# A change to a kernel

A Trainium2 kernel in raw Bass. Each change is traced through the code before it is run; then its result is given, and at the end why.

## The inputs

The reference program's inputs, by name, type and shape:

~~~text
x: float32 [1354, 256]
adj: float32 [1354, 1354]
L0_gnn_Wq: float32 [256, 256]
L0_gnn_bq: float32 [256]
L0_gnn_Wk: float32 [256, 256]
L0_gnn_bk: float32 [256]
L0_gnn_Wv: float32 [256, 256]
L0_gnn_bv: float32 [256]
L1_gnn_W_sa: float32 [256, 256]
L1_gnn_a_sa: float32 [1, 512]
L1_gnn_W_gcnb: float32 [256, 256]
L1_gnn_b_gcnb: float32 [256]
L1_gnn_Wa: float32 [1, 512]
L1_gnn_ba: float32 [1]
L1_gnn_Wb: float32 [1, 512]
L1_gnn_bb: float32 [1]
L2_gnn_W: float32 [256, 256]
L2_gnn_b: float32 [256]
L3_gnn_W: float32 [256, 256]
L3_gnn_U: float32 [256, 256]
~~~

## The kernel

This version passes the check below. Parts that the changes do not touch are left out, as marked.

~~~python
from contextlib import ExitStack
import concourse.bass as bass
from concourse import mybir
ALU = mybir.AluOpType
ACT = mybir.ActivationFunctionType
AX_X = mybir.AxisListType.X
F32 = mybir.dt.float32
F32R = mybir.dt.float32r
BF16 = mybir.dt.bfloat16
P = 128
N = 1354
D = 256
C = D // P
NB = -(-N // P)
LAST = N - (NB - 1) * P
W = D + 2
WA = D + 4
BANK = 512
PER = BANK // P
NG = -(-NB // PER)
NT = NG * NB
CW = [min(BANK, N - g * BANK) for g in range(NG)]
LAG = 15
SLOTS = 15
SLOTS3 = 18
RING = 3
LEAD = 8
# ... lines 28 to 32 left out
def rows(b):
    return LAST if b == NB - 1 else P
def blocks(g):
# ... lines 36 to 41 stand in the diff
    def __init__(self, scores, shifts, moved, values, sums):
# ... lines 43 to 52 stand in the diff
ITEM_BANKS = [0, 1, 7] * 5 + [0, 1] + [2, 0, 1, 2, 0, 1, 2, 0]
def graph_layers_kernel(nc, x, adjT, wq, wk, wvT, wsa, wgcn, w2, w3, w3T, u3T, asa, cols, rws, eye, out):
    with ExitStack() as ctx:
        def sb(name, shape, dt=F32, home=ctx):
            return home.enter_context(nc.sbuf_tensor(name, shape, dt))
        def sem(name):
            return ctx.enter_context(nc.semaphore(name))
        def sems(name, n):
            return [sem(f"{name}{k}") for k in range(n)]
        def f(ap):
# ... lines 63 to 86 stand in the diff
        wb_hi, wb_lo = sb("wb_hi", [P, C, W], F32R), sb("wb_lo", [P, C, W], F32R)
        raw_a, raw_b = sb("raw_a", [P, C, WA]), sb("raw_b", [P, C, W])
        gram = sb("gram", [P, C, D])
        w3T_sb, u3T_sb = sb("w3T_sb", [P, C, D]), sb("u3T_sb", [P, C, D])
        rows_sb = sb("rows_sb", [P, 3 * D + 2])
        cols_sb = sb("cols_sb", [P, 6, C])
        ident = sb("ident", [P, P])
        z_buf = sb("z_buf", [P, 4, D])
        x_stats = sb("x_stats", [P, NB, 6])
        mr_all = sb("mr_all", [P, NB, 2])
# ... lines 97 to 100 left out
        ones = sb("ones", [P, P])
# ... lines 102 to 110 left out
        rs1 = sb("rs1", [P, NB])
        rsi = sb("rsi", [P, NB])
# ... lines 113 to 119 stand in the diff
        def staged(k):
            return s_sb[:, k, :].rearrange("p (c n) -> p c n", c=C)
        wq_sb, wk_sb = staged(11), staged(12)
# ... lines 123 to 129 stand in the diff
            return s_sb[0:rows(n % NB), n % SLOTS, 0:CW[n // NB]]
        def slot3(n):
            k = n % SLOTS3
            return (s_sb[:, k, :] if k < SLOTS else more[:, k - SLOTS, :])[0:rows(n % NB), 0:CW[n // NB]]
# ... lines 134 to 137 left out
        def adj_tile(n):
            gi, j = n // NB, n % NB
            return adjT_sb[0:rows(j), j, gi * BANK:gi * BANK + CW[gi]]
        def rows_b(j):
            return rows(j) + (1 if j == NB - 1 else 0)
        def adj_ring(t, n):
            return t[0:rows_b(n % NB), n % RING, 0:CW[n // NB]]
        def adj_tile_b(n):
# ... lines 146 to 157 stand in the diff
                                                                          "row_in"))
        wsa_in, wg_in, w2_in, w3_in, asa_in = (sem(n) for n in ("wsa_in", "wg_in", "w2_in", "w3_in", "asa_in"))
        x_in, a_in = sems("x_in", NG), sems("a_in", 6)
        out_sent, pads_set, consts_set, prep_v = sem("out_sent"), sem("pads_set"), sem("consts_set"), sem("prep_v")
        gq_mm, rcol_mm, bcol_mm, uw_mm, gram_mm = (sem(n) for n in ("gq_mm", "rcol_mm", "bcol_mm", "uw_mm", "gram_mm"))
        rcol_set, bqk_set, uw_set, gram_set, wlr_set, wext_set = (
            sem(n) for n in ("rcol_set", "bqk_set", "uw_set", "gram_set", "wlr_set", "wext_set"))
        whi, wlo = sems("whi", 7), sems("wlo", 7)
        st, mv, veps, rstd, ln = (sem(n) for n in ("st", "mv", "veps", "rstd", "ln"))
        zd, zt, hhi, hlo, h_set = (sem(n) for n in ("zd", "zt", "hhi", "hlo", "h_set"))
        x_add = sems("x_add", 4)
        t_mm, t_hi, t_lo = sems("t_mm", 2), sems("t_hi", 2), sems("t_lo", 2)
# ... lines 170 to 174 left out
        bv_add, rinv_set = sem("bv_add"), sems("rinv_set", 2)
        idle_set = sem("idle_set")
        nz_set, nz_sum, rdeg_set = sem("nz_set"), sem("nz_sum"), sem("rdeg_set")
        g_mm, ghi, glo, h_mm, h1hi, h1lo, sx_set = (
            sem(n) for n in ("g_mm", "ghi", "glo", "h_mm", "h1hi", "h1lo", "sx_set"))
        left_mm, left_set, half_add, row_hi, row_lo = (sem(n) for n in ("left_mm", "left_set", "half_add", "row_hi", "row_lo"))
        right_set, el_set, el_eps = sem("right_set"), sem("el_set"), sem("el_eps")
        ahi, alo, alo_odd, xb_mm, xa_mm = sem("ahi"), sem("alo"), sem("alo_odd"), sem("xb_mm"), sem("xa_mm")
        masked, ramp_done, e_hi, e_f, e_lo = (sem(n) for n in ("masked", "ramp_done", "e_hi", "e_f", "e_lo"))
        zz_set, zz_max, t2_set, ez_set, al_set, ral_set, t2_scaled = (
# ... lines 185 to 190 stand in the diff
                eng.wait_ge(s, value)
        def h_done(eng, layer, count):
# ... lines 193 to 199 stand in the diff
            return eng.matmul(out_ap, lhs[1], rhs[0], start=False, stop=last)
        block = ctx.enter_context(nc.Block())
        @block.sync
        def _(sp):
            def weight(dst, src, signal):
                sp.dma_start(dst, src.rearrange("(c p) n -> p c n", p=P)).then_inc(signal, 16)
            def x_part(b0, b1, signal):
                sp.dma_start(x_sb[:, b0:b1, :],
                             x[b0 * P:b1 * P, :].rearrange("(b p) d -> p b d", p=P)).then_inc(signal, 16)
# ... lines 209 to 243 left out
        def _(pool):
# ... lines 245 to 248 left out
            def norm(layer, gi):
                b0, b1 = blocks(gi)[0], last_of(gi)
                pool.wait_ge(veps, NG * layer + gi + 1)
                pool.tensor_tensor(mr_all[:, b0:b1, 1], mr_all[:, b0:b1, 1], mhalf[:, 0:1].broadcast_to((P, b1 - b0)),
                                   ALU.pow).then_inc(rstd, 1)
                pool.wait_ge(rstd, NG * layer + gi + 1)
                pool.tensor_tensor(mr_all[:, b0:b1, 0], mr_all[:, b0:b1, 0], mr_all[:, b0:b1, 1],
                                   ALU.mult).then_inc(ln, 1)
# ... lines 257 to 289 left out
            for k in range(LEAD, NT + LEAD):
# ... lines 291 to 294 left out
                if k == 35:
                    norm(2, 1)
            def plus_eye(b):
                r, n = rows(b), (b // PER) * NB + b
                pool.wait_ge(mask2, n + 1)
# ... lines 300 to 314 stand in the diff
                if j:
                    wait(pool, tot_add, 10 * gi + j - 1)
                    r = total[0:rows(j), gi % 2, 0:CW[gi]]
                    pool.tensor_tensor(r, r, slot3(n), ALU.add).then_inc(tot_add, 1)
            for n in range(NT):
                add_total(n)
        @block.scalar
        def _(act):
            def split(k, dst, src, scale=1.0):
# ... lines 324 to 344 stand in the diff
                        act.activation(dst, ps[:, bank, 0:CW[gi]], ACT.Copy, scale=TINY).then_inc(t_hi[a], 1)
                    else:
                        act.activation(dst, ps[:, bank, 0:CW[gi]], ACT.Identity, bias=bqk[:, m:m + 1]).then_inc(t_hi[a], 1)
            def values(b, a):
                bank = (B3 if a else B0).values[b % 2]
                act.wait_ge(v_mm[a], b + 1)
                dst = v3[0:rows(b), b, :] if a else v_hi[0:rows(b), b, 0:D]
                act.activation(dst, ps[0:rows(b), bank, 0:D], ACT.Copy).then_inc(vhi[a], 1)
# ... lines 353 to 416 left out
            for s in range(NB, NT + 13):
# ... lines 418 to 422 left out
                elif s < 27:
                    if s % 2:
                        nonzero((s - 13) // 2 + 4)
                    else:
                        degree((s - 13) // 2 + 4)
# ... lines 428 to 434 stand in the diff
                    g_hi(s - 38)
# ... lines 436 to 442 stand in the diff
            def adj_hi(n):
                wait(act, xb_mm, n - 2)
                if n == 0:
                    act.wait_ge(s_mm[0], NT)
                act.activation(adj_ring(at[0], n), adj_tile_b(n), ACT.Copy).then_inc(ahi, 1)
            def exp1(n):
                act.wait_ge(ramp_done, n + 1)
                wait(act, xa_mm, n - 2)
                j = n % NB
                act.wait_ge(right_set, j // PER + 1)
                bias = minus_r[0:rows(j), j:j + 1]
# ... lines 454 to 487 left out
            lay_left(1)
            z(8, 1)
# ... lines 490 to 500 stand in the diff
            g_hi(10)
            h1_hi(8)
# ... lines 503 to 510 left out
            for k in range(LEAD, NT + LEAD):
# ... lines 512 to 519 left out
                for gi in range(NG):
                    if k == NB * gi + 12:
                        gates_exp(gi)
                    if k == NB * gi + 14:
                        scale_b(gi)
# ... lines 525 to 581 stand in the diff
                    z(9, 3)
                    z(10, 3)
                if 6 <= s <= 8:
# ... lines 585 to 590 stand in the diff
                if s == 10:
                    values(9, 1)
                    values(10, 1)
            def exp3(n):
                gi, j = n // NB, n % NB
                act.wait_ge(s_sub[1], n + 1)
                if j == 0:
                    wait(act, tot_mm, gi - 1)
                    act.activation(total[0:rows(j), gi % 2, 0:CW[gi]], slot3(n), ACT.Exp, scale=-1.0 / TINY)
                act.activation(slot3(n), slot3(n), ACT.Exp, scale=-1.0 / TINY).then_inc(pf[1], 1)
# ... lines 601 to 603 left out
        def _(dve):
            def split_lo(k, dst, src, hi, scale=None):
                dve.wait_ge(whi[k], 1)
                if scale is None:
                    dve.tensor_tensor(dst, src, f(hi), ALU.subtract).then_inc(wlo[k], 1)
                else:
                    dve.scalar_tensor_tensor(out=dst, in0=src, scalar=scale, in1=f(hi), op0=ALU.mult,
                                             op1=ALU.subtract).then_inc(wlo[k], 1)
            def stats(b, layer):
                if layer:
                    dve.wait_ge(x_add[layer - 1], b + 1)
                    dve.wait_ge(zd, NB * (layer - 1) + b + 1)
                dve.bn_stats(x_stats[:, b, :], x_sb[:, b, :]).then_inc(st, 1)
            def aggr(b, layer):
                dve.wait_ge(st, NB * layer + b + 1)
                dve.bn_aggr(mr_all[:, b, :], x_stats[:, b, :]).then_inc(mv, 1)
                if b + 1 == last_of(b // PER):
                    g0 = b // PER * PER
                    dve.wait_ge(mv, NB * layer + b + 1)
                    dve.tensor_scalar(mr_all[:, g0:b + 1, 0], mr_all[:, g0:b + 1, 0], -1.0, None, ALU.mult)
                    dve.tensor_scalar(mr_all[:, g0:b + 1, 1], mr_all[:, g0:b + 1, 1], EPS, None, ALU.add).then_inc(veps, 1)
            def h_lo(b, layer):
                hi, lo = h_block(b, layer)
                dve.wait_ge(hhi, (NB if layer else 0) + b + 1)
# ... lines 628 to 634 stand in the diff
                        dve.scalar_tensor_tensor(out=tT[1][:, m, at_], in0=ps[:, bank, 0:CW[gi]], scalar=TINY,
                                                 in1=f(tT[0][:, m, at_]), op0=ALU.mult, op1=ALU.subtract).then_inc(
                                                     t_lo[a], 1)
                    else:
                        dve.scalar_tensor_tensor(out=tT[1][:, m, at_], in0=ps[:, bank, 0:CW[gi]], scalar=bqk[:, m:m + 1],
                                                 in1=f(tT[0][:, m, at_]), op0=ALU.add, op1=ALU.subtract).then_inc(
# ... lines 641 to 646 left out
            def add(n):
# ... lines 648 to 859 left out
            def join(gi):
                b0, b1 = blocks(gi)[0], last_of(gi)
                dve.wait_ge(xa_mm, NB * (gi + 1))
                dve.wait_ge(el_eps, gi + 1)
                banks = slice(XA_BANKS[0], XA_BANKS[0] + b1 - b0)
# ... lines 865 to 871 left out
                for b in blocks(gi):
                    r, bank, u = rows(b), XA_BANKS[b % PER], t2[0:rows(b), gi % 2, b % PER, :]
                    dve.wait_ge(t2_scaled, b + 1)
                    dve.scalar_tensor_tensor(out=u, in0=ps[0:r, bank, 0:D], scalar=sal[0:r, b:b + 1], in1=u, op0=ALU.mult,
                                             op1=ALU.add).then_inc(joined, 1)
            def add_gated(gi):
                for b in blocks(gi):
                    r = rows(b)
# ... lines 880 to 885 stand in the diff
                stats(b, 1)
            for b in blocks(2):
                aggr(b, 1)
# ... lines 889 to 911 left out
            for k in range(LEAD, NT + LEAD):
# ... lines 913 to 925 left out
                for gi in range(NG):
# ... lines 927 to 930 left out
                    if gi < 2 and k == NB * gi + 22:
                        for b in blocks(gi):
                            stats(b, 2)
# ... lines 934 to 991 stand in the diff
                for b in range(NB):
                    if (b // PER) * NB + b == n:
                        dve.wait_ge(eye_add, b + 1)
                if n >= SLOTS3:
                    k = n - SLOTS3
                    dve.wait_ge(w_set, k + 1)
                    wait(dve, tot_add, 10 * (k // NB) + k % NB)
# ... lines 999 to 1001 left out
            def times_s(n):
                dve.wait_ge(pf[1], n + 1)
                wait(dve, agg[1], n - 2)
                dve.tensor_tensor(ring(w_ring, n), slot3(n), adj_tile(n), ALU.mult).then_inc(w_set, 1)
            def out3(gi):
                dve.wait_ge(tot_mm, gi + 1)
                dve.wait_ge(agg[1], NB * (gi + 1))
                for b in blocks(gi):
                    r, bank = rows(b), B3.shifts[gi % 2]
                    dve.reciprocal(rinv[0:r, b:b + 1], ps[0:r, bank, b % PER:b % PER + 1]).then_inc(rinv_set[1], 1)
                for b in blocks(gi):
                    r, bank = rows(b), B3.sums[b % PER]
# ... lines 1014 to 1033 stand in the diff
            for s in range(NB, NT + LAG - 1):
                for gi in range(NG):
                    if s == NB * gi + 12:
# ... lines 1037 to 1049 left out
        def _(pe):
            def turn(b, layer):
                pe.wait_ge(zd, NB * layer + b + 1)
                if turned_before(b, layer):
                    h_done(pe, layer, turned_before(b, layer))
                for c in range(C):
                    ins = pe.transpose(turned(b, layer)[:, c, :], z_buf[:, b % 4, c * P:(c + 1) * P], ident[:, :])
                ins.then_inc(zt, 1)
            def weight_product(bank, lhsT, rhs):
                for m in range(C):
                    for c in range(C):
                        ins = pe.matmul(ps[:, bank, m * D:(m + 1) * D], lhsT[:, c, m * P:(m + 1) * P], rhs[:, c, :],
                                        start=(c == 0), stop=(c == C - 1))
                return ins
            def weight_column(bank, w, b):
                for m in range(C):
                    for c in range(C):
                        ins = pe.matmul(ps[:, bank, m:m + 1], w[:, c, m * P:(m + 1) * P], b[:, c:c + 1],
                                        start=(c == 0), stop=(c == C - 1))
                return ins
            def project(out_ap, b, layer, w, n):
                h = h_block(b, layer)
                for c in range(C):
# ... lines 1073 to 1081 stand in the diff
                bank = (B3 if a else B0).values[b % 2]
                h_done(pe, layer, b + 1)
                if a:
                    wait(pe, vhi[1], b - 1)
                else:
                    wait(pe, vlo, b - 1)
                n = D if a else W
                project(ps[0:rows(b), bank, 0:n], b, layer, (wb_hi, wb_lo), n).then_inc(v_mm[a], 1)
# ... lines 1090 to 1096 stand in the diff
                        ins = products(pe, ps[:, bank, 0:CW[gi]],
                                       (wa_hi[:, c, m * P:(m + 1) * P], wa_lo[:, c, m * P:(m + 1) * P]),
                                       (hT[0][:, c, at_], hT[1][:, c, at_]), c == 0, c == C - 1)
                    ins.then_inc(t_mm[a], 1)
            def score(n, a):
# ... lines 1102 to 1108 stand in the diff
                    ins = products(pe, ps[0:rows(j), banks.scores[n % 2], 0:CW[gi]],
                                   (hT[0][:, c, mine], hT[1][:, c, mine]), (tT[0][:, c, at_], tT[1][:, c, at_]),
                                   c == 0, c == C - 1)
                ins.then_inc(s_mm[a], 1)
            def turn_max(gi, a):
# ... lines 1114 to 1119 left out
                for b in blocks(gi):
                    k = b % PER
                    ins = pe.transpose(ps[:, bank, k * P:(k + 1) * P], m_sb[:, gi % 2, k * P:(k + 1) * P], ident[:, :])
# ... lines 1123 to 1291 left out
            project_h(9)
            aggregate_b(6)
# ... lines 1294 to 1383 stand in the diff
                pe.wait_ge(w_set, n + 1)
                if n == 0:
                    pe.wait_ge(vhi[1], NB)
                    h_done(pe, 3, NB)
                if n % NB == 0:
                    wait(pe, x_add[3], last_of(gi - 1) if gi else 0)
                for b in blocks(gi):
                    mine = slice((b % PER) * P, (b % PER) * P + rows(b))
                    ins = pe.matmul(ps[0:rows(b), B3.sums[b % PER], 0:D], w_ring[0:k, n % RING, mine], v3[0:k, j, :],
                                    start=(j == 0), stop=(j == NB - 1))
                ins.then_inc(agg[1], 1)
            def add_up(gi):
                pe.wait_ge(tot_add, 10 * (gi + 1))
                pe.wait_ge(s_sub[1], NB * (gi + 1))
                for b in blocks(gi):
                    k = b % PER
                    ins = pe.matmul(ps[0:rows(b), B3.shifts[gi % 2], k:k + 1],
                                    total[:, gi % 2, k * P:k * P + rows(b)], ones[:, 0:1], start=True, stop=True)
                ins.then_inc(tot_mm, 1)
            for s in range(NT + LAG):
                if 6 <= s <= 8:
                    turn(s + 2, 3)
# ... lines 1406 to 1416 stand in the diff
                    make_t(2, 1)
                if s == 10:
                    values(9, 1)
                    values(10, 1)
                for gi in range(NG):
                    if s == NB * gi + 11:
                        if gi < 2:
                            pe.wait_ge(t_lo[1], 2 * NG)
# ... lines 1425 to 1463 left out
~~~

## The check

Each version is built for the chip and then run in the instruction-level simulator with its race detector on. The run must end, and the outputs must be finite and agree with the reference within bounds. A version can fail by a data race, a semaphore race, a deadlock, NaN or inf, wrong values, a read of memory that it has not written, or a refusal by the build. The simulator fills memory that was never written with NaN and refuses most reads of bytes that still belong to an earlier tile.

## Change 1, to the kernel above

~~~diff
--- before.py
+++ after.py
@@ -36,6 +36,8 @@
     return range(g * PER, min((g + 1) * PER, NB))
 def last_of(g):
     return blocks(g)[-1] + 1
+def summed2(n):
+    return SUMS2.index(n) + 1
 def item_bank(kind, b):
     return ITEM_BANKS[ITEMS.index((kind, b))]
 class Banks:
@@ -43,10 +45,15 @@
         self.scores, self.shifts, self.moved, self.values, self.sums = scores, shifts, moved, values, sums
 B0 = Banks([0, 1], [2, 3], [3, 7], [6, 5], [4, 5, 6, 7])
 B3 = Banks([4, 5], [6, 7], [6, 7], [1, 2], [0, 1, 2, 3])
-TURNED = [[2, 4, 1, 0] + [2, 4] * 3 + [2], [3] * NB, [7, 3] * 3 + [7] * 5, [3, 4] * 4 + [3, 0, 3]]
+TURNED = {0: [2, 4, 1, 0] + [2, 4] * 3 + [2], 1: [3] * NB, 3: [4] * 4 + [3] * 4 + [3, 0, 3]}
+TURN_LAYERS = [0, 1, 3]
 XB_BANKS, XA_BANKS = [4, 5, 6, 7], [0, 1, 2, 3]
-P2_BANKS = [4, 5, 6]
-G2_BANKS = [[0, 1, 2, 3], [4, 5, 6, 7], [0, 1, 2]]
+G2_BANKS = [[4, 5, 6, 7], [0, 1, 2, 3], [5, 6, 7]]
+Y_BANKS = [4, 5, 4, 5, 0, 1, 0, 1, 0, 0, 0]
+P2_BANKS = [6, 7, 6, 7, 2, 3, 2, 3, 7, 7, 7]
+SUMS2 = (list(range(8)) + [NB + j for j in range(4)] + list(range(8, NB)) + [NB + j for j in range(4, NB)]
+         + [2 * NB + j for j in range(NB)])
+T3_BANKS = [[0, 1], [6, 7], [6, 7]]
 ITEMS = ([("g", b) for b in range(4)] + [("h", 0), ("h", 1), ("h", 2), ("g", 4), ("h", 3), ("g", 5), ("g", 6), ("left", 0), ("g", 7)]
          + [("h", b) for b in range(4, 8)] + [("left", 1)] + [("g", b) for b in range(8, NB)] + [("h", b) for b in range(8, NB)]
          + [("left", 2)])
@@ -63,24 +70,28 @@
             return ap.bitcast(F32)
         x_sb = sb("x_sb", [P, NB, D])
         adjT_sb = sb("adjT_sb", [P, NB, N])
-        big_hi, big_lo = sb("big_hi", [P, NB * W], F32R), sb("big_lo", [P, NB * W], F32R)
+        with ExitStack() as early:
+            big_hi, big_lo = sb("big_hi", [P, NB * W], F32R, early), sb("big_lo", [P, NB * W], F32R, early)
+        with ExitStack() as late:
+            v3 = sb("v3", [P, NB, D], F32, late)
+            w_ring = sb("w_ring", [P, RING, BANK], F32, late)
+            total = sb("total", [P, 2, BANK], F32, late)
+        sb("big_home", [P, 2 * NB * W])
         mid_hi = sb("mid_hi", [P, NB * C * P], F32R)
         with ExitStack() as early:
             mid_lo = sb("mid_lo", [P, NB * C * P], F32R, early)
         h_mid = sb("h_mid", [P, NB, C, P])
         with ExitStack() as early:
             p_hi, p_lo = sb("p_hi", [P, RING, BANK], F32R, early), sb("p_lo", [P, RING, BANK], F32R, early)
+        with ExitStack() as early:
+            more_masks = sb("more_masks", [P, 2 * RING, BANK], F32R, early)
         more = sb("more", [P, 2 * RING, BANK])
-        with ExitStack() as early:
-            v_hi, v_lo = sb("v_hi", [P, NB, W], F32R, early), sb("v_lo", [P, NB, W], F32R, early)
-        with ExitStack() as late:
-            v3 = sb("v3", [P, NB, D], F32, late)
-            w_ring = sb("w_ring", [P, RING, BANK], F32, late)
-            total = sb("total", [P, 2, BANK], F32, late)
-        sb("v_home", [P, 2 * NB * W])
+        v_hi, v_lo = sb("v_hi", [P, NB, W], F32R), sb("v_lo", [P, NB, W], F32R)
         with ExitStack() as early:
             asa_sb = sb("asa_sb", [P, 2, D], F32, early)
         nz = sb("nz", [P, N + 2], BF16)
+        with ExitStack() as early:
+            s_masks = sb("s_masks", [P, SLOTS, BANK], F32R, early)
         s_sb = sb("s_sb", [P, SLOTS, BANK])
         m_sb = sb("m_sb", [P, 2, BANK])
         wa_hi, wa_lo = sb("wa_hi", [P, C, WA], F32R), sb("wa_lo", [P, C, WA], F32R)
@@ -113,7 +124,9 @@
         sal = sb("sal", [P, NB])
         deg = sb("deg", [P, NB])
         rdeg = sb("rdeg", [P, NB])
-        hT = [t[:, 0:C * N].rearrange("p (c n) -> p c n", c=C) for t in (big_hi, big_lo)]
+        rb = sb("rb", [P, NB])
+        hT0 = [t[:, 0:C * N].rearrange("p (c n) -> p c n", c=C) for t in (big_hi, big_lo)]
+        hT3 = [t[:, :, :].rearrange("p b w -> p (b w)")[:, 0:C * N].rearrange("p (c n) -> p c n", c=C) for t in (v_hi, v_lo)]
         g = [t[:, :].rearrange("p (b w) -> p b w", w=W) for t in (big_hi, big_lo)]
         tT = [t[:, 0:C * N].rearrange("p (c n) -> p c n", c=C) for t in (mid_hi, mid_lo)]
         at = [t[:, 0:RING * BANK].rearrange("p (r n) -> p r n", r=RING) for t in (mid_hi, mid_lo)]
@@ -123,7 +136,8 @@
         bq_rep = s_sb[:, 14, 0:C * P].rearrange("p (c n) -> p c n", c=C)
         left = s_sb[:, 0:3, :]
         t2 = s_sb[:, 3:7, :].rearrange("p (u h) (b d) -> p u (h b) d", u=2, d=D)
-        vb = m_sb[:, :, :].rearrange("p u (h d) -> p (u h) d", d=D)
+        y_sb = [h_mid[:, k, :, :].rearrange("p c n -> p (c n)") for k in (2, 3, 4, 8)]
+        yT_ring = m_sb[:, :, :].rearrange("p u (h c n) -> p (u h) c n", h=2, c=C)
         bv_row, b2_row, g_row = rows_sb[:, 0:D], rows_sb[:, D:2 * D], rows_sb[:, 2 * D:]
         bq_col, bk_col = cols_sb[:, 0, :], cols_sb[:, 1, :]
         def slot(n):
@@ -146,12 +160,30 @@
             gi, j = n // NB, n % NB
             return adjT_sb[0:rows_b(j), j, gi * BANK:gi * BANK + CW[gi]]
         def mask_tile(n):
-            return (p_hi if n % 6 < 3 else p_lo)[0:rows(n % NB), n % 3, 0:CW[n // NB]]
+            if n < 6:
+                t = more_masks[:, n, :]
+            elif n < 8:
+                t = s_masks[:, n + 1, :]
+            elif n < 13:
+                t = mid_hi[:, (n - 8) * BANK:(n - 7) * BANK]
+            elif n < 19:
+                t = (p_hi if n < 16 else p_lo)[:, (n - 13) % RING, :]
+            elif n < 25:
+                t = s_masks[:, n - 10, :]
+            elif n < NT - 1:
+                t = s_masks[:, n - 25, :]
+            else:
+                t = more_masks[:, 0, :]
+            return t[0:rows(n % NB), 0:CW[n // NB]]
+        def yT(b):
+            return yT_ring[:, b % 4 if b < 8 else 2 + b % 2, :, :]
         def h_block(b, layer):
-            return [t[:, :, b * P:b * P + rows(b)] for t in hT]
+            return [t[:, :, b * P:b * P + rows(b)] for t in (hT3 if layer == 3 else hT0)]
         ps = ctx.enter_context(nc.psum_tensor("ps", [P, 8, BANK], F32))
         def turned(b, layer):
             return ps[:, TURNED[layer][b], 0:D].rearrange("p (c n) -> p c n", c=C)
+        def turns_before(layer):
+            return NB * TURN_LAYERS.index(layer)
         def turned_before(b, layer):
             return max((k + 1 for k in range(b) if TURNED[layer][k] == TURNED[layer][b]), default=0)
         cols_in, ident_in, w_in, wv_in, lw_in, row_in = (sem(n) for n in ("cols_in", "ident_in", "w_in", "wv_in", "lw_in",
@@ -185,6 +217,7 @@
             sem(n) for n in ("zz_set", "zz_max", "t2_set", "ez_set", "al_set", "ral_set", "t2_scaled"))
         rs_set, rsi_set, sal_set, joined, th_set = (sem(n) for n in ("rs_set", "rsi_set", "sal_set", "joined", "th_set"))
         p2_mm, h2hi, h2lo, mask2, agg2 = (sem(n) for n in ("p2_mm", "h2hi", "h2lo", "mask2", "agg2"))
+        rb_set, pre_add, y_set, y_turn, y_turned = (sem(n) for n in ("rb_set", "pre_add", "y_set", "y_turn", "y_turned"))
         eye_add, w_set, tot_add, tot_mm = sem("eye_add"), sem("w_set"), sem("tot_add"), sem("tot_mm")
         def wait(eng, s, value):
             if value > 0:
@@ -193,7 +226,7 @@
             if layer in (0, 3):
                 wait(eng, hlo, (NB if layer else 0) + count)
             else:
-                wait(eng, h_set, NB * (layer - 1) + count)
+                wait(eng, h_set, count)
         def products(eng, out_ap, lhs, rhs, first, last):
             eng.matmul(out_ap, lhs[0], rhs[0], start=first, stop=False)
             eng.matmul(out_ap, lhs[0], rhs[1], start=False, stop=False)
@@ -300,15 +333,10 @@
                 pool.tensor_tensor(adjT_sb[0:r, b, b * P:b * P + r], adjT_sb[0:r, b, b * P:b * P + r], ident[0:r, 0:r],
                                    ALU.add).then_inc(eye_add, 1)
             norm(2, 2)
-            for b in range(4):
+            for b in range(NB):
                 plus_eye(b)
-            norm(3, 0)
-            for b in range(4, 8):
-                plus_eye(b)
-            norm(3, 1)
-            for b in range(8, NB):
-                plus_eye(b)
-            norm(3, 2)
+            for gi in range(NG):
+                norm(3, gi)
             def add_total(n):
                 gi, j = n // NB, n % NB
                 pool.wait_ge(w_set, n + 1)
@@ -324,21 +352,30 @@
                 act.activation(dst, src, ACT.Copy, scale=scale).then_inc(whi[k], 1)
             def z(b, layer):
                 act.wait_ge(ln, NG * layer + b // PER + 1)
-                wait(act, zt, NB * layer + b - 3)
+                wait(act, zt, turns_before(layer) + b - 3)
                 act.activation(z_buf[:, b % 4, :], x_sb[:, b, :], ACT.Identity, bias=mr_all[:, b, 0:1],
                                scale=mr_all[:, b, 1:2]).then_inc(zd, 1)
-            def h_full(b, layer):
-                act.wait_ge(zt, NB * layer + b + 1)
-                if layer == 1 and b == 0:
+            def h_full(b):
+                act.wait_ge(zt, turns_before(1) + b + 1)
+                if b == 0:
                     act.wait_ge(s_mm[0], NT)
-                if layer == 2 and b == 0:
-                    act.wait_ge(xb_mm, NT)
-                act.activation(h_mid[:, b, :, 0:rows(b)], turned(b, layer)[:, :, 0:rows(b)], ACT.Relu).then_inc(h_set, 1)
+                act.activation(h_mid[:, b, :, 0:rows(b)], turned(b, 1)[:, :, 0:rows(b)], ACT.Relu).then_inc(h_set, 1)
+            def z2(b):
+                act.wait_ge(ln, NG * 2 + b // PER + 1)
+                wait(act, h2lo, b - 3)
+                act.activation(z_buf[:, b % 4, :], x_sb[:, b, :], ACT.Identity, bias=mr_all[:, b, 0:1],
+                               scale=mr_all[:, b, 1:2]).then_inc(zd, 1)
+            def h2_hi(b):
+                r = rows(b)
+                act.wait_ge(xb_mm, NT)
+                act.wait_ge(ln, NG * 2 + b // PER + 1)
+                act.activation(g[0][0:r, b, 0:D], x_sb[0:r, b, :], ACT.Relu, bias=mr_all[0:r, b, 0:1],
+                               scale=mr_all[0:r, b, 1:2]).then_inc(h2hi, 1)
             def h_hi(b, layer):
-                act.wait_ge(zt, NB * layer + b + 1)
+                act.wait_ge(zt, turns_before(layer) + b + 1)
                 act.activation(h_block(b, layer)[0], turned(b, layer)[:, :, 0:rows(b)], ACT.Relu).then_inc(hhi, 1)
             def t_hi_part(gi, a):
-                for m, bank in enumerate((B3 if a else B0).moved):
+                for m, bank in enumerate(T3_BANKS[gi] if a else B0.moved):
                     dst = tT[0][:, m, gi * BANK:gi * BANK + CW[gi]]
                     act.wait_ge(t_mm[a], 2 * gi + m + 1)
                     if a:
@@ -428,7 +465,7 @@
                 if 33 <= s < 37:
                     z(s - 33, 1)
                 if 36 <= s < 40:
-                    h_full(s - 36, 1)
+                    h_full(s - 36)
                 if s == 37:
                     g_row_hi()
                 if 38 <= s < 42:
@@ -436,7 +473,7 @@
                 if 39 <= s < 43:
                     z(s - 35, 1)
                 if 42 <= s < 46:
-                    h_full(s - 38, 1)
+                    h_full(s - 38)
                     h1_hi(s - 42)
                 if 44 <= s < 46:
                     g_hi(s - 40)
@@ -490,11 +527,11 @@
             z(9, 1)
             z(10, 1)
             adj_hi(3)
-            h_full(8, 1)
+            h_full(8)
             adj_hi(4)
-            h_full(9, 1)
+            h_full(9)
             g_hi(8)
-            h_full(10, 1)
+            h_full(10)
             exp1(0)
             g_hi(9)
             adj_hi(5)
@@ -525,57 +562,60 @@
                     if gi < 2 and k == NB * gi + 20:
                         tanh(gi)
                 if 27 <= k < 31:
-                    z(k - 27, 2)
-                if k in (33, 34, 36, 37):
-                    h_full((33, 34, 36, 37).index(k), 2)
-                if 36 <= k < 40:
-                    z(k - 32, 2)
+                    z2(k - 27)
+                if 33 <= k < 37:
+                    h2_hi(k - 33)
+                if 37 <= k < NT + LEAD:
+                    z2(k - 33)
+                    h2_hi(k - 33)
                 if k == 36:
                     act.wait_ge(uw_mm, 1)
-                    act.activation(gram[:, :, :], ps[:, 6, :].rearrange("p (c n) -> p c n", c=C),
+                    act.activation(gram[:, :, :], ps[:, 3, :].rearrange("p (c n) -> p c n", c=C),
                                    ACT.Copy).then_inc(uw_set, 1)
                 if k == 40:
                     act.wait_ge(gram_mm, 1)
-                    act.activation(gram[:, :, :], ps[:, 6, :].rearrange("p (c n) -> p c n", c=C),
+                    act.activation(gram[:, :, :], ps[:, 3, :].rearrange("p (c n) -> p c n", c=C),
                                    ACT.Copy).then_inc(gram_set, 1)
-            def values2(b):
-                act.wait_ge(p2_mm, b + 1)
-                act.wait_ge(xa_mm, NT)
-                act.activation(v_hi[0:rows(b), b, 0:D], ps[0:rows(b), P2_BANKS[b % 3], 0:D], ACT.Copy).then_inc(h2hi, 1)
-            h_full(4, 2)
-            h_full(5, 2)
-            values2(0)
-            values2(1)
+            def y_out(b):
+                act.wait_ge(rb_set, b // PER + 1)
+                wait(act, y_turn, b - 3)
+                r, bank = rows(b), G2_BANKS[b // PER][b % PER]
+                act.activation(y_sb[b % 4][0:r, :], ps[0:r, bank, 0:D], ACT.Copy).then_inc(y_set, 1)
+            def yT_out(b):
+                act.wait_ge(y_turn, b + 1)
+                wait(act, p2_mm, b - 3 if b < 8 else b - 1)
+                act.activation(yT(b), ps[:, Y_BANKS[b], 0:D].rearrange("p (c n) -> p c n", c=C), ACT.Copy).then_inc(y_turned, 1)
             tanh(2)
-            h_full(6, 2)
-            values2(2)
-            h_full(7, 2)
-            for b in range(3, 8):
-                values2(b)
-            z(8, 2)
-            z(9, 2)
-            z(10, 2)
-            for b in range(8, NB):
-                h_full(b, 2)
-            for b in range(8, NB):
-                values2(b)
             act.wait_ge(w3_in, 16)
             act.wait_ge(g_mm, NB)
             split(5, wb_hi[:, :, 0:D], raw_b[:, :, 0:D])
-            act.wait_ge(p2_mm, NB)
             act.wait_ge(gram_set, 1)
             split(6, wa_hi[:, :, 0:D], gram[:, :, :])
+            for b in range(8, NB):
+                z2(b)
+                h2_hi(b)
             for b in range(4):
+                y_out(b)
+            for b in range(4):
+                yT_out(b)
+            for b in range(4, 8):
+                y_out(b)
+            for b in range(4):
+                yT_out(b + 4)
                 z(b, 3)
-            for b in range(4):
-                h_hi(b, 3)
-            for b in range(4, 8):
-                z(b, 3)
+            h_hi(0, 3)
+            h_hi(1, 3)
+            z(4, 3)
+            h_hi(2, 3)
+            z(5, 3)
+            h_hi(3, 3)
+            z(6, 3)
+            z(7, 3)
+            for b in range(8, NB):
+                y_out(b)
             t_hi_part(0, 1)
-            for b in range(4, 8):
-                h_hi(b, 3)
             for s in range(NB):
-                if s == 3:
+                if s == 6:
                     t_hi_part(1, 1)
                 if s == 5:
                     z(8, 3)
@@ -585,6 +625,10 @@
                     h_hi(s + 2, 3)
                 if s < 8:
                     values(s, 1)
+                if s < 4:
+                    h_hi(s + 4, 3)
+                if s < 3:
+                    yT_out(s + 8)
                 if s == 9:
                     values(8, 1)
                     t_hi_part(2, 1)
@@ -628,7 +672,7 @@
                 dve.scalar_tensor_tensor(out=lo, in0=turned(b, layer)[:, :, 0:rows(b)], scalar=0.0, in1=f(hi), op0=ALU.max,
                                          op1=ALU.subtract).then_inc(hlo, 1)
             def t_lo_part(gi, a):
-                for m, bank in enumerate((B3 if a else B0).moved):
+                for m, bank in enumerate(T3_BANKS[gi] if a else B0.moved):
                     at_ = slice(gi * BANK, gi * BANK + CW[gi])
                     dve.wait_ge(t_hi[a], 2 * gi + m + 1)
                     if a:
@@ -880,6 +924,24 @@
                     dve.wait_ge(th_set, b + 1)
                     dve.scalar_tensor_tensor(out=x_sb[0:r, b, :], in0=t2[0:r, gi % 2, b % PER, :], scalar=0.5,
                                              in1=x_sb[0:r, b, :], op0=ALU.mult, op1=ALU.add).then_inc(x_add[1], 1)
+            def mask_2(n):
+                if 8 <= n < 13:
+                    dve.wait_ge(xb_mm, NT)
+                elif 13 <= n < 19:
+                    dve.wait_ge(xa_mm, NT)
+                elif n == NT - 1:
+                    dve.wait_ge(agg2, 1)
+                dve.tensor_scalar(mask_tile(n), adj_tile(n), 0.0, None, ALU.not_equal).then_inc(mask2, 1)
+            def h2_lo(b):
+                r = rows(b)
+                dve.wait_ge(zd, 2 * NB + b + 1)
+                dve.wait_ge(h2hi, b + 1)
+                if b == 0:
+                    dve.memset(f(g[0][:, :, D:D + 1]), 1.0)
+                    dve.memset(f(g[0][:, :, D + 1:W]), 0.0)
+                    dve.memset(f(g[1][:, :, D:W]), 0.0)
+                dve.scalar_tensor_tensor(out=g[1][0:r, b, 0:D], in0=z_buf[0:r, b % 4, :], scalar=0.0, in1=f(g[0][0:r, b, 0:D]),
+                                         op0=ALU.max, op1=ALU.subtract).then_inc(h2lo, 1)
             g_lo(6)
             add_out(2)
             for b in blocks(2):
@@ -934,58 +996,62 @@
                     if gi < 2 and k == NB * gi + 23:
                         for b in blocks(gi):
                             aggr(b, 2)
-            def values2_lo(b):
-                r, bank = rows(b), P2_BANKS[b % 3]
-                dve.wait_ge(h2hi, b + 1)
-                dve.tensor_tensor(v_lo[0:r, b, 0:D], ps[0:r, bank, 0:D], f(v_hi[0:r, b, 0:D]), ALU.subtract).then_inc(h2lo, 1)
-            def mask_2(n):
-                wait(dve, agg2, n - 5)
-                dve.wait_ge(xa_mm, NT)
-                dve.tensor_scalar(mask_tile(n), adj_tile(n), 0.0, None, ALU.not_equal).then_inc(mask2, 1)
-            def out2(gi):
-                dve.wait_ge(agg2, NB * (gi + 1))
-                for b in blocks(gi):
-                    r, bank = rows(b), G2_BANKS[gi][b % PER]
-                    dve.wait_ge(rdeg_set, 1)
-                    dve.scalar_tensor_tensor(out=x_sb[0:r, b, :], in0=ps[0:r, bank, 0:D], scalar=rdeg[0:r, b:b + 1],
-                                             in1=x_sb[0:r, b, :], op0=ALU.mult, op1=ALU.add).then_inc(x_add[2], 1)
+                if 14 <= k < 22:
+                    mask_2(k - 14)
+                if 34 <= k < NT + LEAD:
+                    h2_lo(k - 34)
+                if k == 39:
+                    mask_2(8)
+                    mask_2(9)
+                if k == 40:
+                    mask_2(10)
+                    mask_2(11)
+                    mask_2(12)
+            def count_b(gi):
+                b0, b1 = blocks(gi)[0], last_of(gi)
+                banks = slice(G2_BANKS[gi][0], G2_BANKS[gi][0] + b1 - b0)
+                dve.wait_ge(agg2, summed2(NB * gi + NB - 1))
+                dve.wait_ge(rdeg_set, 1)
+                dve.tensor_tensor(rb[:, b0:b1], ps[:, banks, D], rdeg[:, b0:b1], ALU.mult).then_inc(rb_set, 1)
+                dve.wait_ge(rb_set, gi + 1)
+                for b in blocks(gi):
+                    r = rows(b)
+                    dve.scalar_tensor_tensor(out=x_sb[0:r, b, :], in0=b2_row[0:r, :], scalar=rb[0:r, b:b + 1],
+                                             in1=x_sb[0:r, b, :], op0=ALU.mult, op1=ALU.add).then_inc(pre_add, 1)
+            def out2(b):
+                r = rows(b)
+                dve.wait_ge(p2_mm, b + 1)
+                dve.wait_ge(pre_add, b + 1)
+                dve.scalar_tensor_tensor(out=x_sb[0:r, b, :], in0=ps[0:r, P2_BANKS[b], 0:D], scalar=rdeg[0:r, b:b + 1],
+                                         in1=x_sb[0:r, b, :], op0=ALU.mult, op1=ALU.add).then_inc(x_add[2], 1)
+                stats(b, 3)
+                aggr(b, 3)
+            h2_lo(7)
             join(2)
-            values2_lo(0)
-            mask_2(0)
-            values2_lo(1)
+            mask_2(13)
+            mask_2(14)
             add_gated(2)
             for b in blocks(2):
                 stats(b, 2)
             for b in blocks(2):
                 aggr(b, 2)
-            mask_2(1)
-            for b in range(2, 6):
-                values2_lo(b)
-                mask_2(b)
-            values2_lo(6)
-            values2_lo(7)
-            mask_2(6)
-            mask_2(7)
+            for n in range(15, 19):
+                mask_2(n)
             for b in range(8, NB):
-                values2_lo(b)
-            for n in range(8, NT):
+                h2_lo(b)
+                mask_2(2 * b + 3)
+                mask_2(2 * b + 4)
+            for n in range(25, NT):
                 mask_2(n)
-                if n == 8:
-                    split_lo(5, wb_lo[:, :, 0:D], raw_b[:, :, 0:D], wb_hi[:, :, 0:D])
-                if n == 9:
-                    split_lo(6, wa_lo[:, :, 0:D], gram[:, :, :], wa_hi[:, :, 0:D])
-                if n == NB + 3:
-                    out2(0)
-                if NB + 4 <= n < NB + 8:
-                    stats(n - NB - 4, 3)
-                    aggr(n - NB - 4, 3)
-                if n == 2 * NB + 3:
-                    out2(1)
-                if 2 * NB + 4 <= n < 2 * NB + 8:
-                    h_lo(n - 2 * NB - 4, 3)
-                if 2 * NB + 4 <= n < 2 * NB + 8:
-                    stats(n - 2 * NB, 3)
-                    aggr(n - 2 * NB, 3)
+            split_lo(5, wb_lo[:, :, 0:D], raw_b[:, :, 0:D], wb_hi[:, :, 0:D])
+            split_lo(6, wa_lo[:, :, 0:D], gram[:, :, :], wa_hi[:, :, 0:D])
+            for gi in range(2):
+                count_b(gi)
+                for b in blocks(gi):
+                    out2(b)
+            for b in range(4):
+                h_lo(b, 3)
+            count_b(2)
             def add3(n):
                 gi, j = n // NB, n % NB
                 dve.wait_ge(s_mm[1], n + 1)
@@ -1014,20 +1080,17 @@
                     dve.wait_ge(rinv_set[1], b + 1)
                     dve.scalar_tensor_tensor(out=x_sb[0:r, b, :], in0=ps[0:r, bank, 0:D], scalar=rinv[0:r, b:b + 1],
                                              in1=x_sb[0:r, b, :], op0=ALU.mult, op1=ALU.add).then_inc(x_add[3], 1)
-            out2(2)
-            for b in blocks(2):
-                stats(b, 3)
-            for b in blocks(2):
-                aggr(b, 3)
             t_lo_part(0, 1)
-            for b in range(4, 8):
-                h_lo(b, 3)
             for s in range(NB):
+                if 1 <= s < 5:
+                    h_lo(s + 3, 3)
                 if 6 <= s <= 8:
                     h_lo(s + 2, 3)
                 add3(s)
                 running(s, 1, ALU.min)
-                if s == 3:
+                if 2 <= s < 5:
+                    out2(s + 6)
+                if s == 6:
                     t_lo_part(1, 1)
                 if s == 9:
                     t_lo_part(2, 1)
@@ -1073,9 +1136,9 @@
                     ins = products(pe, out_ap, (h[0][:, c, :], h[1][:, c, :]), (w[0][:, c, 0:n], w[1][:, c, 0:n]),
                                    c == 0, c == C - 1)
                 return ins
-            def project_full(out_ap, b, w, n, last=True):
+            def project_full(out_ap, b, w, n):
                 for c in range(C):
-                    ins = pe.matmul(out_ap, h_mid[:, b, c, 0:rows(b)], w[:, c, 0:n], start=(c == 0), stop=(last and c == C - 1))
+                    ins = pe.matmul(out_ap, h_mid[:, b, c, 0:rows(b)], w[:, c, 0:n], start=(c == 0), stop=(c == C - 1))
                 return ins
             def values(b, a):
                 layer = 3 if a else 0
@@ -1090,7 +1153,13 @@
             def make_t(gi, a):
                 layer = 3 if a else 0
                 h_done(pe, layer, last_of(gi))
-                for m, bank in enumerate((B3 if a else B0).moved):
+                if a and gi == 0:
+                    pe.wait_ge(y_turned, 8)
+                if a and gi == 1:
+                    pe.wait_ge(y_set, NB)
+                    pe.wait_ge(x_add[2], NB)
+                hT = hT3 if a else hT0
+                for m, bank in enumerate(T3_BANKS[gi] if a else B0.moved):
                     wait(pe, t_lo[a], 2 * (gi - 1) + m + 1)
                     at_ = slice(gi * BANK, gi * BANK + CW[gi])
                     for c in range(C):
@@ -1102,7 +1171,10 @@
                 gi, j = n // NB, n % NB
                 banks, layer = (B3, 3) if a else (B0, 0)
                 pe.wait_ge(t_lo[a], 2 * gi + 2)
-                h_done(pe, layer, max(j + 1, 8) if a else j + 1)
+                h_done(pe, layer, j + 1)
+                if a and n == 1:
+                    pe.wait_ge(y_set, 9)
+                hT = hT3 if a else hT0
                 wait(pe, s_add[a], n - 1)
                 at_, mine = slice(gi * BANK, gi * BANK + CW[gi]), slice(j * P, j * P + rows(j))
                 for c in range(C):
@@ -1294,90 +1366,83 @@
             project_h(10)
             lay_left(2)
             aggregate_b(7)
-            def project2(b):
-                bank = P2_BANKS[b % 3]
-                h_done(pe, 2, b + 1)
-                pe.wait_ge(w2_in, 16)
-                if b < 3:
-                    pe.wait_ge(t2_set, NB)
-                    if b == 2:
-                        pe.wait_ge(gram_set, 1)
-                else:
-                    pe.wait_ge(h2lo, b - 2)
-                out_ap = ps[0:rows(b), bank, 0:D]
-                project_full(out_ap, b, raw_a, D, last=False)
-                pe.matmul(out_ap, ones[0:1, 0:rows(b)], b2_row[0:1, :], start=False, stop=True).then_inc(p2_mm, 1)
             for k in range(LEAD, NT + LEAD):
                 if k < NT and k % NB:
                     aggregate_b(k)
                 aggregate_a(k - LEAD)
                 if k < NT and k % NB == 0:
                     aggregate_b(k)
-                if k == 32:
-                    turn(0, 2)
-                if k == 33:
-                    pe.wait_ge(joined, 8)
-                    turn(1, 2)
                 if k == 34:
                     pe.wait_ge(lw_in, 32)
-                    pe.wait_ge(t2_set, NB)
-                    weight_product(6, u3T_sb, w3T_sb).then_inc(uw_mm, 1)
-                if k in (35, 36):
-                    turn(k - 33, 2)
-                if k in (38, 39):
-                    project2(k - 38)
-                if k == 39:
+                    pe.wait_ge(joined, 8)
+                    weight_product(3, u3T_sb, w3T_sb).then_inc(uw_mm, 1)
+                if k == 38:
                     pe.wait_ge(uw_set, 1)
-                    weight_product(6, w3T_sb, gram).then_inc(gram_mm, 1)
-                if k == 38:
-                    turn(4, 2)
-                if k == 39:
-                    turn(5, 2)
+                    weight_product(3, w3T_sb, gram).then_inc(gram_mm, 1)
             def aggregate2(n):
                 gi, j = n // NB, n % NB
                 pe.wait_ge(mask2, n + 1)
                 pe.wait_ge(h2lo, j + 1)
-                if n == 0:
-                    pe.wait_ge(joined, NB)
-                    h_done(pe, 2, 6)
-                if n == NB:
-                    pe.wait_ge(h2lo, NB)
-                    h_done(pe, 2, NB)
-                if n == 2 * NB:
-                    pe.wait_ge(x_add[2], PER)
+                if j == 0:
+                    if gi == 0:
+                        pe.wait_ge(t2_set, NB)
+                    elif gi == 1:
+                        pe.wait_ge(joined, NB)
+                        pe.wait_ge(gram_set, 1)
+                    else:
+                        pe.wait_ge(y_turned, 4)
+                        pe.wait_ge(x_add[2], 4)
                 k, m = rows(j), mask_tile(n)
                 for b in blocks(gi):
                     mine = slice((b % PER) * P, (b % PER) * P + rows(b))
-                    out_ap = ps[0:rows(b), G2_BANKS[gi][b % PER], 0:D]
-                    pe.matmul(out_ap, m[:, mine], v_hi[0:k, j, 0:D], start=(j == 0), stop=False)
-                    ins = pe.matmul(out_ap, m[:, mine], v_lo[0:k, j, 0:D], start=False, stop=(j == NB - 1))
+                    out_ap = ps[0:rows(b), G2_BANKS[gi][b % PER], 0:W]
+                    pe.matmul(out_ap, m[:, mine], g[0][0:k, j, :], start=(j == 0), stop=False)
+                    ins = pe.matmul(out_ap, m[:, mine], g[1][0:k, j, :], start=False, stop=(j == NB - 1))
                 ins.then_inc(agg2, 1)
-            turn(6, 2)
-            project2(2)
-            turn(7, 2)
-            project2(3)
-            for n in range(4):
+            def turn_y(b):
+                pe.wait_ge(y_set, b + 1)
+                if b == 8:
+                    pe.wait_ge(t_lo[1], 1)
+                elif b % 4 >= 2 or b > 8:
+                    pe.wait_ge(y_turned, b - 1 if b < 8 else b)
+                for c in range(C):
+                    ins = pe.transpose(ps[:, Y_BANKS[b], c * P:(c + 1) * P], y_sb[b % 4][:, c * P:(c + 1) * P], ident[:, :])
+                ins.then_inc(y_turn, 1)
+            def project2(b):
+                pe.wait_ge(y_turned, b + 1)
+                pe.wait_ge(w2_in, 16)
+                if b == 8:
+                    pe.wait_ge(y_set, NB)
+                elif b > 8:
+                    pe.wait_ge(x_add[2], b)
+                elif b % 4 < 2:
+                    pe.wait_ge(y_set, b + 3)
+                else:
+                    pe.wait_ge(x_add[2], b - 1)
+                for c in range(C):
+                    ins = pe.matmul(ps[0:rows(b), P2_BANKS[b], 0:D], yT(b)[:, c, 0:rows(b)], raw_a[:, c, 0:D], start=(c == 0),
+                                    stop=(c == C - 1))
+                ins.then_inc(p2_mm, 1)
+            for n in SUMS2[:15]:
                 aggregate2(n)
-                project2(n + 4)
-            aggregate2(4)
-            aggregate2(5)
-            for b in range(8, NB):
-                turn(b, 2)
-            aggregate2(6)
-            aggregate2(7)
-            for b in range(8, NB):
-                project2(b)
-            for n in range(8, NT):
-                aggregate2(n)
-                if 2 * NB + 1 <= n < 2 * NB + 5:
-                    pe.wait_ge(x_add[2], PER if n == 2 * NB + 1 else 2 * PER)
-                    turn(n - 2 * NB - 1, 3)
-                if n == 2 * NB + 8:
-                    pe.wait_ge(wlo[6], 1)
-                    pe.wait_ge(x_add[2], 2 * PER)
-                    make_t(0, 1)
-            for b in range(4, 8):
-                turn(b, 3)
+            for j in range(4, NB):
+                aggregate2(NB + j)
+                if 5 <= j < 9:
+                    turn_y(j - 5)
+                if 6 <= j < 10:
+                    project2(j - 6)
+            for j in range(NB):
+                aggregate2(2 * NB + j)
+                if 1 <= j < 5:
+                    turn_y(j + 3)
+                if 2 <= j < 6:
+                    project2(j + 2)
+                if 6 <= j < 10:
+                    if j == 6:
+                        pe.wait_ge(y_turned, 4)
+                    turn(j - 6, 3)
+            pe.wait_ge(wlo[6], 1)
+            make_t(0, 1)
             def aggregate3(n):
                 gi, j = n // NB, n % NB
                 k = rows(j)
@@ -1406,11 +1471,18 @@
                 if s < NT:
                     score(s, 1)
                 if s == 0:
-                    pe.wait_ge(x_add[2], NB)
                     pe.wait_ge(wlo[5], 1)
                 if s < 8:
                     values(s, 1)
-                if s == 3:
+                if s < 4:
+                    if s == 0:
+                        pe.wait_ge(x_add[2], 8)
+                    turn(s + 4, 3)
+                if s < 3:
+                    turn_y(s + 8)
+                if 1 <= s < 4:
+                    project2(s + 7)
+                if s == 6:
                     make_t(1, 1)
                 if s == 9:
                     values(8, 1)
~~~

### Trace

1. Hunks in order.
 - Helpers: `summed2`, `Y_BANKS`, `P2_BANKS`, `SUMS2`, `T3_BANKS`, new `G2_BANKS`, and `TURNED` without layer 2.
 - SBUF: `v3`, `w_ring`, `total` move over `big_hi/big_lo`; `more_masks` and `s_masks` are added; `v_hi/v_lo` become permanent.
 - Views: `hT0`, `hT3`, `y_sb` (in `h_mid`), `yT_ring` (in `m_sb`); `vb` goes.
 - `mask_tile` gets a table over `more_masks`, `s_masks`, `mid_hi`, `p_hi/p_lo`.
 - New semaphores `rb_set`, `pre_add`, `y_set`, `y_turn`, `y_turned`.
 - Pool: `plus_eye` before `norm(3, ·)`.
 - Activation: `z2`, `h2_hi`, `y_out`, `yT_out`; gram reads move to bank 3.
 - Vector: early `mask_2`, `h2_lo`, `count_b`, `out2(b)`.
 - PE: `aggregate2` on h2 first, then `turn_y`, `project2`, and layer 3 reordered.

2. Turn counts. `turns_before` gives 0, 11, 22 for layers 0, 1, 3. `zt` rises once per `turn`, 33 in all. `z(0, 3)` waits for 22 + 0 - 3 = 19. `zd` still gets 11 from `z2`, so `NB * 3 + b + 1` in `turn(b, 3)` is reachable. The z_buf reuse by `z(0, 3)` also follows `ln`, hence layer 3's statistics, hence `h2_lo`. Counts agree.

3. Summation order. `SUMS2` holds 0–7, 11–14, 8–10, 15–21, 22–32: 8 + 4 + 3 + 7 + 11 = 33. `summed2(10)` = 15, `summed2(21)` = 22, `summed2(32)` = 33. PE issues `SUMS2[:15]`, then 15–21, then 22–32, the same order. Group 0 uses banks 4–7, group 1 banks 0–3, so the interleaved groups share no bank.

4. Are 258 columns legal and initialised? `0:W` is 1032 bytes, within a 2 KiB bank. `h2_lo(0)` does memsets of columns D:W in both `g` parts after `h2hi`, which follows `xb_mm` NT, and the next op's `h2lo` releases PE. Column D of `g[0]` is one, so `ps[:, banks, D]` is the mask count, and rb times b2 is the right bias. For block 10, partitions 74–127 of bank 7 hold older data from the 128-row `moved` products; those rb entries are not used.

5. Gram on bank 3. At k=34 PE waits `joined` 8, so blocks 4–7 in banks 0–3 are read out; group 2 of `aggregate_a` uses banks 0–2. Disjoint.

6. y buffers. `y_sb` takes floats 512–1280 and 2048–2304 of `h_mid`, which shares bytes with `mid_lo`, i.e. `tT[1]`. `t_lo_part(0, 1)` writes 0–512 and 1354–1866, missing them. Part 1 writes 512–1024 and 1866–2378, which do overlap, but `make_t(1, 1)` waits `y_set` NB and PE has issued `turn_y(10)` before it; matmuls complete in order by the Trainium skill's TensorE page. That closes it.

7. `yT_ring` for b = 8, 9, 10 uses slots 2, 3, 2, all in `m_sb[:, 1, :]`, away from group 0's running minimum in half 0. Slot 2 for b=10 waits `p2_mm` 9. Good.

8. Where do the mask bytes lie? The allocations read, in order: `with ExitStack() as early: p_hi, p_lo = ... [P, RING, BANK]`, then a second `with ExitStack() as early: more_masks = ... [P, 2 * RING, BANK]`, then `more`. Each early stack closes before the next allocation. This pattern is how `mid_lo` and `h_mid`, or `big_hi/big_lo`, `v3…` and `big_home`, are made to share bytes. p_hi plus p_lo is 2 × 3 × 2048 = 12288 bytes per partition; `more_masks` is 6 × 2048 = 12288. So `more_masks[:, 0..2]` is `p_hi` slots 0..2, and `more_masks[:, 3..5]` is `p_lo` slots 0..2. `more_masks` overlays not only `more` but the p rings too.

9. Does anything order masks 0–5 against the users of the p rings? In the vector loop, `if 14 <= k < 22: mask_2(k - 14)`. For n = 0, `mask_2` has no wait at all: `8 <= n < 13`, `13 <= n < 19` and `n == NT - 1` are all false. It writes `more_masks[:, 0, :]`, that is `p_hi` slot 0. At k=14 PE stands near `aggregate_a(6)` of 33. The removed `mask_2` had `dve.wait_ge(xa_mm, NT)` before every write into `p_hi/p_lo`, and the new one keeps it for 13–18, also in `p_hi/p_lo`. `exp1` waits `xa_mm` n - 2, a ring of three. The lines that write the exponent tile itself are left out, but these waits point to the p rings being live until `xa_mm` reaches 33. Layer 1's own vector waits bound mask 0 only to some early item, so Activation's next ring write there (n = 9) and PE's read of n = 6 share the bytes with nothing between.

10. Does the finding stand without the left-out lines? Take masks 0 and 13. `mask_tile(13)` is `p_hi[:, 0, :]`, the bytes of `mask_tile(0)`. Vector issues `mask_2(13)` after `join(2)`, with `dve.wait_ge(xa_mm, NT)` only. PE's `aggregate2(0)` waits `mask2` 1, `h2lo` 1 and `t2_set` NB, then reads mask 0. No wait on `agg2` stands before `mask_2(13)`; the only one in `mask_2` is `elif n == NT - 1: dve.wait_ge(agg2, 1)`. Nor does PE's read precede `xa_mm` NT: it is issued after the last `aggregate_a`. So the read of mask 0 and the overwrite by mask 13 are unordered, on printed lines alone. The same holds for 1/14, 2/15 and 3–5/16–18.

11. Could values survive? Whichever lands first, mask 13 (group 1, j=2) is not mask 0, and layer 1's exponents would also be overwritten by zeros and ones. Values would be wrong as well, but finite.

12. Remaining places. `s_masks` 0–6 overlay `left` and `t2`; masks 25–31 come after the `x_add[1]` waits in `stats(b, 2)`, which cover `add_gated(2)`, the last to consume t2. `turn(0, 3)` into bank 4 waits `y_turned` 4, so `yT_out(2)` has read it. `make_t(0, 1)` waits `y_turned` 8 for banks 0 and 1. No cycle shows among `y_out`, `turn_y` and `project2` for b = 0–3: y_out 0–3 need only `rb_set` 1. Whether left-out lines use `vb` cannot be seen.

13. Weighing. The overlay of `more_masks` on `p_hi/p_lo` gives unordered accesses on every schedule: first masks 0–5 into the ring that layer 1 still uses, then masks 13–18 over unread masks 0–5. The race detector is expected to report this before any output is compared, so a data race is forecast ahead of wrong values.

Verdict before the run: it fails with a data race (chance of passing: 6 in 100).

### Result

The version read memory that it had not written, or went out of bounds.

~~~text
RuntimeError: Attempt to read data for sbuf tensor p_hi (id: 17) accessed memory that's potentially conflicting with
  - more_masks (line 64, 
~~~

## Trying a fix

Steps 8 and 9 of the trace found it: `more_masks`, named in the message, occupies the bytes of `p_hi` while layer 1 still reads that ring. Step 10 adds the reuse by masks 13–18. Both pairings need separate storage or ordering, so the mask table is redistributed.

~~~diff
--- before.py
+++ after.py
@@ -84,6 +84,4 @@
         with ExitStack() as early:
             p_hi, p_lo = sb("p_hi", [P, RING, BANK], F32R, early), sb("p_lo", [P, RING, BANK], F32R, early)
-        with ExitStack() as early:
-            more_masks = sb("more_masks", [P, 2 * RING, BANK], F32R, early)
         more = sb("more", [P, 2 * RING, BANK])
         v_hi, v_lo = sb("v_hi", [P, NB, W], F32R), sb("v_lo", [P, NB, W], F32R)
@@ -161,18 +159,15 @@
             return adjT_sb[0:rows_b(j), j, gi * BANK:gi * BANK + CW[gi]]
         def mask_tile(n):
-            if n < 6:
-                t = more_masks[:, n, :]
-            elif n < 8:
-                t = s_masks[:, n + 1, :]
-            elif n < 13:
-                t = mid_hi[:, (n - 8) * BANK:(n - 7) * BANK]
-            elif n < 19:
-                t = (p_hi if n < 16 else p_lo)[:, (n - 13) % RING, :]
-            elif n < 25:
-                t = s_masks[:, n - 10, :]
-            elif n < NT - 1:
-                t = s_masks[:, n - 25, :]
+            k = n if n < 26 else n - 26
+            if k < 2:
+                t = s_masks[:, k + 7, :]
+            elif k < 7:
+                t = mid_hi[:, (k - 2) * BANK:(k - 1) * BANK]
+            elif k < 13:
+                t = (p_hi if k < 10 else p_lo)[:, (k - 7) % RING, :]
+            elif k < 19:
+                t = s_masks[:, k - 4, :]
             else:
-                t = more_masks[:, 0, :]
+                t = s_masks[:, k - 19, :]
             return t[0:rows(n % NB), 0:CW[n // NB]]
         def yT(b):
@@ -926,10 +921,10 @@
                                              in1=x_sb[0:r, b, :], op0=ALU.mult, op1=ALU.add).then_inc(x_add[1], 1)
             def mask_2(n):
-                if 8 <= n < 13:
+                if 2 <= n < 7:
                     dve.wait_ge(xb_mm, NT)
-                elif 13 <= n < 19:
+                elif 7 <= n < 26:
                     dve.wait_ge(xa_mm, NT)
-                elif n == NT - 1:
-                    dve.wait_ge(agg2, 1)
+                elif n >= 26:
+                    dve.wait_ge(agg2, summed2(n - 26))
                 dve.tensor_scalar(mask_tile(n), adj_tile(n), 0.0, None, ALU.not_equal).then_inc(mask2, 1)
             def h2_lo(b):
@@ -997,15 +992,15 @@
                         for b in blocks(gi):
                             aggr(b, 2)
-                if 14 <= k < 22:
-                    mask_2(k - 14)
+                if 20 <= k < 22:
+                    mask_2(k - 20)
                 if 34 <= k < NT + LEAD:
                     h2_lo(k - 34)
                 if k == 39:
-                    mask_2(8)
-                    mask_2(9)
+                    mask_2(2)
+                    mask_2(3)
                 if k == 40:
-                    mask_2(10)
-                    mask_2(11)
-                    mask_2(12)
+                    mask_2(4)
+                    mask_2(5)
+                    mask_2(6)
             def count_b(gi):
                 b0, b1 = blocks(gi)[0], last_of(gi)
@@ -1029,6 +1024,6 @@
             h2_lo(7)
             join(2)
-            mask_2(13)
-            mask_2(14)
+            for n in range(7, 15):
+                mask_2(n)
             add_gated(2)
             for b in blocks(2):
~~~

The p rings receive masks 7–12 only after `xa_mm` reaches 33. Seven late masks reuse the tiles of masks 0–6, each after its `agg2` count; those sums need none of the late masks, so no cycle appears. Issue order still matches `mask2`, and no space is added. Left-out users of `s_sb` slots 7 and 8, and hidden faults in the reordered layer 3, remain the main risks. Chance of passing: 62 in 100.

The patched version passed the check.

The pass confirms that the redistributed masks remove the refused overlay; it proves neither each hunk alone nor behaviour on a chip, where the version was not run. The patch cures the fault. Masks 0–12 are all issued later than in the failing version, and masks 26–32 each wait for their own `agg2` count, where before only mask 32 waited on `agg2`. Masks 7–25 also repeat an `xa_mm` wait that `join(2)` has already passed on the vector queue.

## Why change 1 failed

The rule is the check's: most reads of bytes that still belong to an earlier tile are refused. A mask of the next layer may enter a slot of the exponent ring only after layer 1's last use of that slot's bytes, and its bytes may take another mask only after the sum that reads the first.

Before the change both waits stood in `mask_2`: `dve.wait_ge(xa_mm, NT)` and `wait(dve, agg2, n - 5)`, over a ring of six mask tiles.

A chip could be harmed too: the Trainium skill's overview calls unsynchronised access to the same memory a real hazard. The lines that write and read the exponents are left out; that layer 1 still uses the ring when mask 0 is written is inferred from the waits in `exp1` and from the refused read of `p_hi`. The reuse of mask 0's bytes by mask 13 is unordered on printed lines.

The trace in hindsight. Steps 8 and 9 reached the cause, but step 13 forecast a data race, weighing the race detector only against wrong values. The check's own sentence on bytes of an earlier tile was never set beside the two names, `p_hi` and `more_masks`, on one address. It makes a refusal possible as soon as a ring slot is read under its own name while a mask was the last to write it.

Step 10's second fault is real by the printed waits: `mask_2(13)` may overwrite mask 0 before `aggregate2(0)` reads it. No run showed it separately. The patched version puts mask 13 in `s_masks[:, 9, :]`, away from mask 0.

A third place was missed. In the failing version mask 32 shares `p_hi` slot 0 with mask 13, yet waits only for `agg2` 1; mask 13 is read as the eleventh of `SUMS2`. In the patched version mask 32 takes the bytes of mask 6 and waits for `summed2(6)` = 7.

Two smaller steps were also off. Step 11's "Whichever lands first" is false for masks 0 and 13: when PE reads first, mask 13 does that read no harm. Step 4 misnames the old data in bank 7: column D there was last written by group 0's 128-row sum for block 3, though those entries are indeed not used.

To carry over. When a new tile overlays a ring still in use, compute its address from the allocation stacks and require each first write to be ordered after the last preceding use of its bytes under the old name, and any later use of that name to start with a fresh write after the new tile's last read. Where the bytes carry two tile names, weigh the simulator's ownership refusal as well as the race detector.
